# A change to a kernel

A Trainium2 kernel in Tile. Each change is traced through the code before it is run; then its result is given, and at the end why.

## The inputs

From the reference program:

~~~python
kernel_name = 'mk_hybrid_d1_jaxref_r8_bd9ab5'
~~~

The reference program's inputs, by name, type and shape:

~~~text
L0_attn_a_x: float32 [4, 1024, 256]
L0_attn_a_lora_start_indices: int32 [4]
L0_attn_a_Wq: float32 [256, 256]
L0_attn_a_Aq: float32 [4, 16, 256]
L0_attn_a_Bq: float32 [4, 256, 16]
L0_attn_a_Wk: float32 [256, 256]
L0_attn_a_Ak: float32 [4, 16, 256]
L0_attn_a_Bk: float32 [4, 256, 16]
L0_attn_a_Wv: float32 [256, 256]
L0_attn_a_Av: float32 [4, 16, 256]
L0_attn_a_Bv: float32 [4, 256, 16]
L0_attn_a_Wo: float32 [256, 256]
L0_attn_a_Ao: float32 [4, 16, 256]
L0_attn_a_Bo: float32 [4, 256, 16]
L0_attn_b_w_in: float32 [256, 1288]
L0_attn_b_conv_w: float32 [768, 4]
L0_attn_b_conv_b: float32 [768]
L0_attn_b_dt_bias: float32 [8]
L0_attn_b_A_log: float32 [8]
L0_attn_b_D: float32 [8]
L0_attn_b_norm_w: float32 [512]
L0_attn_b_w_out: float32 [512, 256]
L0_ffn_Wr: float32 [256, 4]
L0_ffn_br: float32 [4]
L0_ffn_Wg: float32 [4, 256, 1024]
L0_ffn_Wu: float32 [4, 256, 1024]
L0_ffn_Wd: float32 [4, 1024, 256]
~~~

## The kernel

This version passes the check below. Parts that the changes do not touch are left out, as marked.

~~~python
import math
from contextlib import ExitStack
from itertools import chain, count
import numpy as np
import concourse.bass as bass
import concourse.tile as tile
from concourse import mybir
from concourse._compat import with_exitstack
F32 = mybir.dt.float32
F32R = mybir.dt.float32r
I32 = mybir.dt.int32
AF = mybir.ActivationFunctionType
ALU = mybir.AluOpType
AX = mybir.AxisListType
P = 128
NB, SEQ, D = 4, 1024, 256
NBLK = SEQ // P
NH, DK = 16, 16
HG = NH // 4
NLORA, RANK = 4, 16
LR = NLORA * RANK
NE, DFF = 4, 1024
DIN, DST, DCONV, NMH, HD = 512, 128, 4, 8, 64
NCC = (DIN + 2 * DST) // P
EPS = 1e-5
MASKED = -1e30
TB = 512
NTOK = NB * SEQ
W_ROW = 2 * D + 2
FT = 256
NT = NTOK // FT + NE - 1
REG = NTOK + FT
OOB = 1 << 24
def bcast(ap, axis, n):
    a = ap.unsqueeze(axis)
    shape = list(a.shape)
    shape[axis] = n
    return a.to_broadcast(shape)
@with_exitstack
def hybrid_block(ctx: ExitStack, tc: tile.TileContext, t, out: bass.AP):
    nc = tc.nc
    keep = ctx.enter_context(tc.tile_pool(name="keep", bufs=1))
    psum_now = {}
    def psum_pool(name, two, one):
        pool = tc.tile_pool(name=name, bufs=1, space=bass.MemoryType.PSUM)
        psum_now.update(two=two, one=one)
        return pool
    def ps2(name):
        return psum_now["pool"].tile([P, 2, 512], F32, tag="two", name=name, bufs=psum_now["two"])
    def ps1(name):
        return psum_now["pool"].tile([P, 512], F32, tag="one", name=name, bufs=psum_now["one"])
    mats = keep.tile([P, 2, P], F32, tag="mats", name="mats")
    nc.sync.dma_start(mats, t["mats"].rearrange("m p c -> p m c"))
    ident, tri = mats[:, 0, :], mats[:, 1, :]
    ones = keep.tile([P, P], F32, tag="ones", name="ones")
    nc.vector.memset(ones, 1.0)
    wr = keep.tile([P, 2, NE], F32, tag="wr", name="wr")
    br = keep.tile([P, NE], F32, tag="br", name="br")
    nc.gpsimd.dma_start(wr, t["Wr"].rearrange("(k p) e -> p k e", p=P))
    nc.gpsimd.dma_start(br, t["br"].partition_broadcast(P))
    def counted(shape, pattern, name, base=0, by_partition=0):
        i = keep.tile([P, *shape], I32, tag=f"{name}_i", name=f"{name}_i")
        nc.gpsimd.iota(i, pattern=pattern, base=base, channel_multiplier=by_partition)
        f = keep.tile([P, *shape], F32, tag=name, name=name)
        nc.vector.tensor_copy(f, i)
        return f
    rank = counted([NE], [[-1, NE]], "rank", base=NE)
    region = counted([NE], [[REG, NE]], "region", base=-1)
    which = counted([NE], [[1, NE]], "which")
    tile_no = counted([NT], [[1, NT]], "tile_no")
    in_tile = counted([NT, FT // P], [[0, NT], [P, FT // P]], "in_tile", by_partition=1)
    token_no = keep.tile([P, NTOK // P], I32, tag="token_no", name="token_no")
    nc.gpsimd.iota(token_no, pattern=[[P, NTOK // P]], base=0, channel_multiplier=1)
    goes_on = keep.tile([P, NE, 4], F32, tag="goes_on", name="goes_on")
    nc.vector.memset(goes_on, 1.0)
    nc.vector.memset(goes_on[:, :, 0:1], 0.0)
    def evacuate(n, dst, src):
        if n % 2:
            nc.scalar.copy(dst, src)
        else:
            nc.vector.tensor_copy(dst, src)
    def rsqrt(v, name):
        n = v.shape[1]
        bits = keep.tile([P, n], I32, tag=f"rs_bits{n}", name=f"rs_bits_{name}", bufs=2)
        y = bits.bitcast(F32)
        u = keep.tile([P, n], F32, tag=f"rs_u{n}", name=f"rs_u_{name}", bufs=2)
        nc.vector.tensor_single_scalar(bits, v.bitcast(I32), 1, op=ALU.logical_shift_right)
        nc.vector.tensor_scalar(bits, bits, -1.0, float(0x5F3759DF), op0=ALU.mult, op1=ALU.add)
        for i in range(3):
            nc.vector.tensor_tensor(u, y, y, ALU.mult)
            nc.vector.scalar_tensor_tensor(u, u, -0.5, v, op0=ALU.mult, op1=ALU.mult)
            nc.vector.scalar_tensor_tensor(v if i == 2 else y, u, 1.5, y, op0=ALU.add, op1=ALU.mult)
    def silu2(dst, src, t):
        nc.scalar.activation(t, src, AF.Tanh, scale=0.5)
        nc.vector.scalar_tensor_tensor(dst, t, 1.0, src, op0=ALU.add, op1=ALU.mult)
    def layernorm(pool, xs, xln, name):
        n = xs.shape[1]
        stats = pool.tile([P, n, 6], F32, tag="ln_stats", name=f"stats_{name}", bufs=2)
        mv = pool.tile([P, n, 2], F32, tag="ln_mv", name=f"mv_{name}", bufs=2)
        rstd = pool.tile([P, n], F32, tag="ln_rstd", name=f"rstd_{name}", bufs=2)
# ... lines 101 to 105 left out
        shift = pool.tile([P, n], F32, tag="ln_shift", name=f"shift_{name}", bufs=2)
        nc.vector.scalar_tensor_tensor(shift, mv[:, :, 0], -1.0, rstd, op0=ALU.mult, op1=ALU.mult)
        for i in range(n):
            nc.scalar.activation(
                xln[:, i, :], xs[:, i, :], AF.Identity, bias=shift[:, i : i + 1], scale=rstd[:, i : i + 1]
            )
    def transposed(xln, dst, name):
        for k in range(2):
            pt = ps1(f"xT_{name}_{k}")
            for i in range(4):
                nc.tensor.transpose(pt[:, i * P : (i + 1) * P], xln[:, i, k * P : (k + 1) * P], ident)
            evacuate(k, dst[:, k, :], pt)
    sorted_rows = tc.dram_tile([NE * REG, W_ROW], F32, name="sorted_rows")
    x_mid = tc.dram_tile([NTOK, D], F32, name="x_mid")
    blank = keep.tile([P, W_ROW // 2], F32, tag="blank", name="blank")
    nc.vector.memset(blank, 0.0)
    def fill():
        for r in range(0, NE * REG, 1024):
            nc.sync.dma_start(
                sorted_rows[r : r + 1024, :].rearrange("(p i) (h w) -> p (i h) w", p=P, h=2), bcast(blank, 1, 16)
            )
            yield
    def apart(write):
        tc.declare_no_dep(write.ins, group=counts["group"], reason="rows of its own")
        tc.add_to_no_dep_group(counts["group"], write.ins)
        counts["writes"].append(write.ins.name)
    def after_writes(gather):
        for written in counts["writes"]:
            tc.add_manual_dep(
                gather.ins,
                written,
                mybir.DependencyInfo(mybir.DependencyClass.Sync, mybir.DependencyReason.DATA),
                reason="its rows",
            )
    def small(shape, tag, name, dtype=F32, bufs=2):
        return keep.tile([P, *shape], dtype, tag=tag, name=f"{tag}_{name}", bufs=bufs)
    def new_rows(name):
        return rows_from["pool"].tile([P, 4, W_ROW], F32, tag="rows", name=f"rows_{name}", bufs=rows_from["bufs"])
    rows_from = {}
    counts = {}
    def reset_counts(name):
        counts.update(group=f"rows_{name}", writes=[])
        for what, tag in (("now", "count"), ("done", "done")):
            counts[what] = small([NE], tag, name)
            nc.vector.memset(counts[what], 0.0)
    def send(rows, tok0, name):
        for _ in send_parts(rows, tok0, name):
            pass
    def send_parts(rows, tok0, name):
        xln = rows[:, :, 0:D]
# ... lines 156 to 179 left out
        nc.vector.reciprocal(rows[:, :, 2 * D], total)
        nc.vector.tensor_copy(rows[:, :, 2 * D + 1].bitcast(I32), token_no[:, tok0 // P : tok0 // P + 4])
        yield
        pc = ps1(f"rank_{name}")
        flat = chosen.rearrange("p n e -> p (n e)")
        nc.tensor.matmul(pc[:, 0 : 4 * NE], tri, flat, start=True, stop=True)
        nc.tensor.matmul(pc[:, 4 * NE : 8 * NE], ones, flat, start=True, stop=True)
        within = pc[:, 0 : 4 * NE].rearrange("p (n e) -> p n e", e=NE)
        blocks = pc[:, 4 * NE : 8 * NE].rearrange("p (n e) -> p e n", e=NE)
        before, now = counts["now"], small([NE], "count", name)
        run = small([NE, 4], "run", name)
        per = small([NE, 4], "per", name)
# ... lines 192 to 199 left out
        )
        nc.vector.tensor_tensor(now, before, run[:, :, 3], ALU.add)
        counts["now"] = now
        nc.vector.tensor_tensor(run, run, per, ALU.subtract)
        place = small([4, NE], "place", name)
# ... lines 205 to 209 left out
        slot = small([4], "slot", name)
        nc.vector.tensor_reduce(slot, place, axis=AX.X, op=ALU.add)
        slot_i = small([4], "slot_i", name, I32)
        nc.vector.tensor_copy(slot_i, slot)
        for i in range(4):
            apart(
                nc.gpsimd.indirect_dma_start(
                    out=sorted_rows,
                    out_offset=bass.IndirectOffsetOnAxis(ap=slot_i[:, i : i + 1], axis=0),
                    in_=rows[:, i, :],
                    in_offset=None,
                )
            )
    def tile_table(name, n_tiles, last):
        cnt, done = counts["now"], counts["done"]
        n_i = small([NE], "n_i", name, I32)
        n_t = small([NE], "n_t", name)
        nc.vector.tensor_single_scalar(n_t, cnt, float(FT - 1 if last else 0), op=ALU.add)
        nc.vector.tensor_copy(n_i, n_t)
        nc.vector.tensor_single_scalar(n_i, n_i, FT.bit_length() - 1, op=ALU.logical_shift_right)
        nc.vector.tensor_copy(n_t, n_i)
        nc.vector.tensor_tensor(n_t, n_t, done, ALU.subtract)
        end = small([NE], "end", name)
        nc.vector.tensor_tensor_scan(end, ones[:, 0:NE], n_t, 0.0, op0=ALU.mult, op1=ALU.add)
        first = small([NE], "first", name)
        nc.vector.tensor_tensor(first, end, n_t, ALU.subtract)
        def table(tag):
            return small([NT, NE], tag, name, bufs=1)[:, 0:n_tiles, :]
        tiles = bcast(tile_no[:, 0:n_tiles], 2, NE)
        is_in, j, part = table("is_in"), table("j"), table("part")
        nc.vector.tensor_tensor(is_in, tiles, bcast(end, 1, n_tiles), ALU.is_lt)
        nc.vector.tensor_tensor(j, tiles, bcast(first, 1, n_tiles), ALU.subtract)
        nc.vector.tensor_single_scalar(part, j, 0.0, op=ALU.is_ge)
        nc.vector.tensor_tensor(is_in, is_in, part, ALU.mult)
        nc.vector.tensor_tensor(j, j, bcast(done, 1, n_tiles), ALU.add)
        nc.vector.tensor_single_scalar(j, j, float(FT), op=ALU.mult)
        def summed(value, tag):
            r = small([NT], tag, name)[:, 0:n_tiles]
            nc.vector.tensor_tensor(part, value, is_in, ALU.mult)
            nc.vector.tensor_reduce(r, part, axis=AX.X, op=ALU.add)
            return r
        expert = summed(bcast(which, 1, n_tiles), "expert")
        left = table("left")
        nc.vector.tensor_tensor(left, bcast(cnt, 1, n_tiles), j, ALU.subtract)
        limit = summed(left, "limit")
        nc.vector.tensor_tensor(left, j, bcast(region, 1, n_tiles), ALU.add)
        nc.vector.tensor_single_scalar(left, left, 1.0, op=ALU.add)
        row = summed(left, "row")
        steer = small([2, NT], "steer", name, I32)
        nc.vector.tensor_copy(steer[:, 0, 0:n_tiles], expert)
        nc.vector.tensor_copy(steer[:, 1, 0:n_tiles], row)
        over = small([NT, FT // P], "over", name, bufs=1)[:, 0:n_tiles, :]
        nc.vector.tensor_tensor(over, in_tile[:, 0:n_tiles, :], bcast(limit, 2, FT // P), ALU.is_ge)
        nc.vector.tensor_single_scalar(over, over, float(OOB), op=ALU.mult)
        over_i = small([NT, FT // P], "over_i", name, I32)
        nc.vector.tensor_copy(over_i[:, 0:n_tiles, :], over)
        if not last:
            taken, now = small([NE], "taken", name), small([NE], "done", name)
            nc.vector.tensor_scalar(taken, first, -1.0, float(n_tiles), op0=ALU.mult, op1=ALU.add)
            nc.vector.tensor_single_scalar(taken, taken, 0.0, op=ALU.max)
            nc.vector.tensor_tensor(taken, taken, n_t, ALU.min)
            nc.vector.tensor_tensor(now, done, taken, ALU.add)
            counts["done"] = now
            return steer, None, over_i
        slots = small([NT, FT // P], "slots", name, bufs=1)[:, 0:n_tiles, :]
        slots_i = small([NT, FT // P], "slots_i", name, I32, bufs=1)
        nc.vector.tensor_tensor(slots, in_tile[:, 0:n_tiles, :], bcast(row, 2, FT // P), ALU.add)
        nc.vector.tensor_tensor(slots_i[:, 0:n_tiles, :], slots, over, ALU.add)
        return steer, slots_i, over_i
    pf = ctx.enter_context(tc.tile_pool(name="ffn", bufs=1))
    ffn_bufs = dict(t_rows=2, t_xT=2, t_h=4, t_to=2)
    w_places, w_taken = [(pf, 3)] * 3, count()
    def ffn_tile(n, table, dst, name):
        steer, slots, over = table
        def mine(shape, tag, name, dtype=F32):
            return pf.tile([P, *shape], dtype, tag=tag, name=f"{tag}_{name}", bufs=ffn_bufs[tag])
        def weight(shape, which):
            pool, bufs = w_places[next(w_taken) % len(w_places)]
            return pool.tile([P, *shape], F32, tag="t_w", name=f"t_{which}_{name}", bufs=bufs)
        rows = mine([FT // P, W_ROW], "t_rows", name)
        e = nc.sync.value_load(steer[0:1, 0, n : n + 1], min_val=0, max_val=NE - 1)
        if slots is None:
            row = nc.sync.value_load(steer[0:1, 1, n : n + 1], min_val=0, max_val=NE * REG - FT)
            after_writes(nc.sync.dma_start(rows, sorted_rows[bass.ds(row, FT), :].rearrange("(i p) w -> p i w", p=P)))
        else:
            nc.gpsimd.memset(rows, 0.0)
            for i in range(FT // P):
                after_writes(
                    nc.gpsimd.indirect_dma_start(
                        out=rows[:, i, :],
                        out_offset=None,
                        in_=sorted_rows,
                        in_offset=bass.IndirectOffsetOnAxis(ap=slots[:, n, i : i + 1], axis=0),
                        bounds_check=NE * REG - 1,
                        oob_is_err=False,
                    )
                )
        w = {}
        for which in ("Wg", "Wu"):
            w[which] = weight([2, DFF], which)
            nc.sync.dma_start(
                w[which], t[which].rearrange("e d f -> (e d) f")[bass.ds(e * D, D), :].rearrange("(k p) f -> p k f", p=P)
            )
        yield
        pt = ps1(f"xT_{name}").rearrange("p (k i c) -> p k i c", k=2, i=2)
        for i in range(FT // P):
            for k in range(2):
                nc.tensor.transpose(pt[:, k, i, :], rows[:, i, k * P : (k + 1) * P], ident)
        xT = mine([2, FT], "t_xT", name)
        nc.vector.tensor_copy(xT.rearrange("p k (i c) -> p k i c", i=2), pt)
        yield
        wd = weight([DFF // P, D], "Wd")
        nc.sync.dma_start(
            wd, t["Wd"].rearrange("e f d -> (e f) d")[bass.ds(e * DFF, DFF), :].rearrange("(f p) d -> p f d", p=P)
        )
        hs = []
        for q in range(DFF // P // 2):
            gu = ps2(f"gu_{name}_{q}").rearrange("p f (w c) -> p f w c", w=2)
            for i in range(2):
                f = 2 * q + i
                for j, which in enumerate(("Wg", "Wu")):
                    for k in range(2):
                        nc.tensor.matmul(
                            gu[:, i, j, :], w[which][:, k, f * P : (f + 1) * P], xT[:, k, :], start=(k == 0), stop=(k == 1)
                        )
            h = mine([2, FT], "t_h", f"{name}_{q}")
            silu2(h, gu[:, :, 0, :], h)
            nc.vector.scalar_tensor_tensor(h, h, 0.5, gu[:, :, 1, :], op0=ALU.mult, op1=ALU.mult)
            hs.append(h)
            yield
        xo = rows[:, :, D : 2 * D]
        to = mine([FT // P], "t_to", name, I32)
        nc.gpsimd.tensor_tensor(to, rows[:, :, 2 * D + 1].bitcast(I32), over[:, n, :], ALU.add)
        for i in range(FT // P):
            y = ps1(f"y_{name}_{i}")[:, 0:D]
            for f in range(DFF // P):
                nc.tensor.matmul(
                    y,
                    hs[f // 2][:, f % 2, i * P : (i + 1) * P],
                    wd[:, f, :],
                    start=(f == 0),
                    stop=(f == DFF // P - 1),
                )
            nc.vector.scalar_tensor_tensor(
                xo[:, i, :], y, rows[:, i, 2 * D : 2 * D + 1], xo[:, i, :], op0=ALU.mult, op1=ALU.add
            )
            nc.gpsimd.indirect_dma_start(
                out=dst,
                out_offset=bass.IndirectOffsetOnAxis(ap=to[:, i : i + 1], axis=0),
                in_=xo[:, i, :],
                in_offset=None,
                bounds_check=NTOK - 1,
                oob_is_err=False,
            )
            yield
    def full_tiles(n):
        return max(0, -(-(n - NE * (FT - 1)) // FT))
    def one_by_one(n_tiles, dst, name):
        table = tile_table(name, n_tiles, last=False)
        tiles = [ffn_tile(n, table, dst, f"{name}_{n}") for n in range(n_tiles)]
        if tiles:
            next(tiles[0])
            yield
            yield
            yield
        for now, after in zip(tiles, [*tiles[1:], iter(())]):
            for q in range(1 + DFF // P // 2):
                next(now)
                if q == DFF // P // 2:
                    next(after, None)
                yield
            for _ in range(FT // P):
                next(now)
                yield
    def ffn_some(n_tiles, dst, name):
        yield from in_turn(n_tiles, tile_table(name, n_tiles, last=False), dst, name)
    def in_turn(n_tiles, table, dst, name):
        tiles = [ffn_tile(n, table, dst, f"{name}_{n}") for n in range(n_tiles)]
        next(tiles[0])
        yield
        next(tiles[0])
        for now, after in zip(tiles, [*tiles[1:], iter(())]):
            for q in range(DFF // P // 2):
                yield
                next(now)
                if q == 0:
                    next(after, None)
            next(after, None)
            for _ in range(FT // P):
                yield
                next(now)
    def ffn_rest(n_tiles, dst, name):
        yield from in_turn(n_tiles, tile_table(name, n_tiles, last=True), dst, name)
    def attention(pa):
        def loaded(shape, tag, src, engine, dtype=F32):
            w = pa.tile(shape, dtype, tag=tag, name=tag)
            engine.dma_start(w, src)
            return w
        starts_i = loaded([LR, NLORA], "starts_i", t["starts"].partition_broadcast(LR), nc.scalar, I32)
        owner = loaded([LR, 1], "owner", t["owner"], nc.scalar)
        bt_qkv = loaded([LR, HG, 3, 64], "bt_qkv", t["b_qkv"], nc.scalar)
        a_qkv = loaded([LR, 3, D], "a_qkv", t["a_qkv"], nc.scalar)
        rope = amats = bt_o = a_o = wo = None
        def load_more():
            nonlocal rope, amats, bt_o, a_o, wo
            rope = loaded([P, NBLK, 2, DK], "rope", t["rope"].rearrange("(n p) w e -> p n w e", p=P), nc.sync)
            amats = loaded([P, P], "amats", t["amats"][0], nc.sync)
            bt_o = loaded([LR, D], "bt_o", t["b_o"], nc.sync)
            a_o = loaded([LR, D], "a_o", t["a_o"], nc.sync)
            wo = loaded([P, 2, D], "wo", t["w_o"].rearrange("(k p) o -> p k o", p=P), nc.sync)
        starts = pa.tile([LR, NLORA], F32, tag="starts", name="starts")
        nc.vector.tensor_copy(starts, starts_i)
        below = pa.tile([LR, NB, NLORA], F32, tag="below", name="below")
        for b in range(NB):
            nc.vector.tensor_single_scalar(below[:, b, :], starts, float(b), op=ALU.is_le)
        ids = pa.tile([LR, NB], F32, tag="ids", name="ids")
        nc.vector.tensor_reduce(ids, below, axis=AX.X, op=ALU.add)
        nc.vector.tensor_scalar(ids, ids, -1.0, 0.0, op0=ALU.add, op1=ALU.max)
        msk = pa.tile([LR, NB], F32, tag="msk", name="msk")
        nc.vector.tensor_scalar(msk, ids, owner[:, 0:1], None, op0=ALU.is_equal)
        sels = []
        for p in range(2):
            w = pa.tile([P, P], F32, tag="sel", name=f"sel_{p}", bufs=2)
            nc.gpsimd.memset(w, 0.0)
            for a in range(2):
                nc.gpsimd.memset(w[64 * a + 32 * p : 64 * a + 32 * p + 2, :], 1.0)
            r = pa.tile([P, P], F32R, tag="sel_r", name=f"sel_r_{p}", bufs=2)
            nc.vector.tensor_copy(r, w)
            sels.append(r)
        vs = []
        for i in range(3):
            v = pa.tile([P, NBLK, 3 * (DK + 1) + 32], F32, tag=f"v{i}", name=f"v{i}")
            nc.gpsimd.memset(v, 0.0)
            nc.vector.memset(v[:, :, DK : 4 * (DK + 1) : DK + 1], 1.0)
            vs.append(v)
        mm = pa.tile([P, 4, P], F32, tag="mm", name="mm")
        nc.gpsimd.memset(mm, 0.0)
        dens = tc.dram_tile([NB * HG * 2, 4 * 512], F32, name="dens")
        def merge(b, weff):
            btm = pa.tile([LR, HG, 3, 64], F32, tag="btm", name=f"btm_{b}")
            nc.vector.tensor_scalar_mul(btm, bt_qkv, msk[:, b : b + 1])
            for k in range(2):
                pm = ps2(f"merge_{b}_{k}")
                for h in range(2):
                    for w in range(3):
                        nc.tensor.matmul(
                            pm[:, h, 0:384].rearrange("p (c w e) -> p c w e", c=2, w=3)[:, :, w, :],
                            a_qkv[:, w, k * P : (k + 1) * P],
                            btm[:, 2 * h : 2 * h + 2, w, :],
                            start=True,
                            stop=True,
                        )
                nc.vector.tensor_tensor(
# ... lines 463 to 466 left out
                )
            return weff
        def merge_o(b):
            btmo = pa.tile([LR, D], F32, tag="btmo", name=f"btmo_{b}")
            nc.vector.tensor_scalar_mul(btmo, bt_o, msk[:, b : b + 1])
            weffo = pa.tile([P, 2, D], F32, tag="weffo", name=f"weffo_{b}")
            pm = ps1(f"mergeo_{b}").rearrange("p (k o) -> p k o", k=2)
            for k in range(2):
                nc.tensor.matmul(pm[:, k, :], a_o[:, k * P : (k + 1) * P], btmo, start=True, stop=True)
            nc.vector.tensor_tensor(weffo, pm, wo, ALU.add)
            return weffo
        class Batch:
            pass
        batches = {}
        def begin(b):
            B = batches[b] = Batch()
            B.xT = pa.tile([P, 2, SEQ], F32, tag="xT", name=f"xT_{b}")
            B.o = [pa.tile([P, SEQ], F32, tag="o", name=f"o_{b}_{k}", bufs=3) for k in range(2)]
            for g in range(2):
                other = b == 0 and g == 1
                xln = pa.tile([P, 4, D], F32, tag="pe" if other else "x", name=f"x_{b}_{g}", bufs=4 if other else 1)
                nc.sync.dma_start(xln, t["x"][b, g * TB : (g + 1) * TB].rearrange("(n p) d -> p n d", p=P))
                if g == 0:
                    weff = pa.tile([P, 2, HG * 192], F32, tag="weff", name=f"weff_{b}")
                    nc.sync.dma_start(weff, t["w_qkv"].rearrange("(k p) o -> p k o", p=P))
                if b == 0:
                    yield
# ... lines 494 to 499 left out
        def finish(b, g):
            B = batches[b]
            rows = new_rows(f"a{b}_{g}")
            nc.sync.dma_start(
                rows[:, :, D : 2 * D], t["x"][b, g * TB : (g + 1) * TB].rearrange("(n p) d -> p n d", p=P)
            )
# ... lines 506 to 516 left out
            yield
            yield from send_parts(rows, b * SEQ + g * TB, f"a{b}_{g}")
            yield
        def one_of_two(name):
            return ps2(name)[:, 0, :]
        one_now = one_of_two
        class Heads:
            def __init__(self, n):
                self.n, self.b, self.c = n, n // HG, n % HG
                self.name = f"{self.b}_{self.c}"
                self.v = vs[n % 3]
                self.q, self.k, self.mneg, self.qtok, self.ktok = {}, {}, {}, {}, {}
                self.mx = None
            def project(self, bp, by=nc.gpsimd):
# ... lines 531 to 547 left out
                qk = pa.tile([P, 2, 8, DK], F32, tag="qk", name=f"qk_{name}", bufs=2)
                nc.scalar.copy(qk.rearrange("p n j e -> p n (j e)"), pp[:, :, 0:128])
                t1 = pa.tile([P, 2, 8, DK], F32, tag="rope1", name=f"rope1_{name}", bufs=2)
                t2 = pa.tile([P, 2, 8, DK], F32, tag="rope2", name=f"rope2_{name}")
# ... lines 552 to 561 left out
                for which, (tag, his, los) in enumerate((("qtok", (0, 3), (1, 2)), ("ktok", (0, 2), (1, 3)))):
                    w = pa.tile([P, 2, 4, 4, DK], F32, tag=tag, name=f"{tag}_{name}", bufs=2 + 2 * which)
# ... lines 564 to 572 left out
            def turn(self, half, which, p):
                src, dst = ((self.qtok, self.q), (self.ktok, self.k))[which]
                pt = one_now(f"turn_{self.name}_{half}_{which}_{p}")
                for i in range(4):
                    nc.tensor.transpose(
                        pt[:, i * P : (i + 1) * P],
                        src[2 * half + i // 2][:, i % 2, 2 * p : 2 * p + 2].rearrange("p j w e -> p (j w e)"),
                        ident,
                    )
                tag = "qk"[which] + "s"
                dst[p, half] = pa.tile([P, 512], F32R, tag=tag, name=f"{tag}_{self.name}_{half}_{p}", bufs=8)
                nc.scalar.copy(dst[p, half], pt)
            def piece(self, u):
                if u in (2, 3, 6, 7):
                    self.project(u % 4 - 2 + u // 6 * 2)
                elif u in (4, 5):
                    self.turn(0, 0, u - 4)
                elif u in (8, 9):
                    self.turn(0, 1, u - 8)
                elif u in (12, 13):
                    for p in range(2):
                        self.turn(1, u - 12, p)
            def maxima(self, qb, h):
                if self.mx is None:
                    self.mx = pa.tile([P, NBLK, 4, 2], F32, tag="mx", name=f"mx_{self.name}", bufs=2)
                keys = (qb + 1) * P
                w = min(512, keys - 512 * h)
                for p in range(2):
                    sc = ps2(f"s1_{self.name}_{qb}_{h}_{p}")
                    for a in range(2):
                        r = slice(64 * a, 64 * a + 64)
                        nc.tensor.matmul(
                            sc[:, a, 0:w],
                            self.q[p, qb // 4][r, qb % 4 * P : (qb % 4 + 1) * P],
                            self.k[p, h][r, 0:w],
                            start=True,
                            stop=True,
                        )
                    if 512 * h + w == keys:
                        nc.vector.tensor_tensor(sc[:, :, w - P : w], sc[:, :, w - P : w], bcast(amats, 1, 2), ALU.add)
                    nc.vector.tensor_reduce(self.mx[:, qb, 2 * p : 2 * p + 2, h], sc[:, :, 0:w], axis=AX.X, op=ALU.max)
            def negated(self, qt):
                neg = pa.tile([P, 4, 4], F32, tag="neg", name=f"neg_{self.name}_{qt}", bufs=2)
                if qt == 0:
                    nc.vector.tensor_single_scalar(neg, self.mx[:, 0:4, :, 0], -1.0, op=ALU.mult)
                else:
                    nc.vector.tensor_reduce(neg, self.mx[:, 4:8, :, :], axis=AX.X, op=ALU.max, negate=True)
                neg4 = neg.rearrange("p n (q a) -> p n a q", q=2)
                mm4 = mm.rearrange("p n (a q r) -> p n a q r", a=2, q=2)
# ... lines 622 to 628 left out
                self.mneg[qt] = pa.tile([P, 512], F32R, tag="mneg", name=f"mneg_{self.name}_{qt}", bufs=3)
                nc.vector.tensor_copy(self.mneg[qt], pt)
            def exps(self, qt, kc):
                off = max(0, kc * P - qt * 512)
                pes = []
                for p in range(2):
# ... lines 635 to 645 left out
                    pe = pa.tile([P, 2, 512], F32, tag="pe", name=f"pe_{self.name}_{qt}_{kc}_{p}", bufs=4)
# ... lines 647 to 652 left out
                    pes.append(pe)
                return off, pes
            def weigh(self, qt, kc, off, pes):
                nkc = 4 * (qt + 1)
                if kc == 0:
                    self.acc = psum_now["pool"].tile([P, 512], F32, tag="acc", name=f"acc_{self.name}_{qt}", bufs=1)
# ... lines 659 to 668 left out
            def divide(self, qt):
                B, name, n = batches[self.b], f"{self.name}_{qt}", 2 * self.n + qt
                cols = slice(qt * 512, (qt + 1) * 512)
                raw = pa.tile([P, 512], F32, tag="raw", name=f"raw_{name}")
                nc.vector.tensor_copy(raw, self.acc)
                den = pa.tile([P, DK], F32, tag="den", name=f"den_{name}", bufs=2)
                for j in range(4):
                    nc.sync.dma_start(
                        den[32 * j : 32 * j + 32, :], raw[32 * j + DK : 32 * j + DK + 1, :].rearrange("o (s e) -> o s e", e=DK)
                    )
                r0 = 64 * (self.c % 2)
                for j in range(4):
                    nc.sync.dma_start(
                        B.o[self.c // 2][r0 + 16 * j : r0 + 16 * j + 16, cols], raw[32 * j : 32 * j + DK, :]
                    )
                nc.vector.reciprocal(den, den)
                nc.sync.dma_start(dens[n].rearrange("(p e) -> p e", e=DK), den)
                if self.c % 2 == 0:
                    B.inv = getattr(B, "inv", {})
                    B.inv[qt] = pa.tile([P, 512], F32, tag="inv", name=f"inv_{name}", bufs=2)
                for j in range(4):
                    nc.sync.dma_start(
                        B.inv[qt][r0 + 16 * j : r0 + 16 * j + 16, :],
                        dens[n, j * 512 : (j + 1) * 512].partition_broadcast(DK),
# ... lines 693 to 699 left out
        def look(H, u):
            qb, h = first_pass[u]
            H.maxima(qb, h)
            if (qb, h) == (3, 0):
                H.negated(0)
            if u == len(first_pass) - 1:
                H.negated(1)
        first = begin(0)
        next(first)
        load_more()
        next(first)
        next(first)
        next(first)
        H, after = heads[0], heads[1]
        H.project(0)
        H.project(1, nc.vector)
        for _ in first:
            pass
        for which in range(2):
            for p in range(2):
                H.turn(0, which, p)
        beside = [
            lambda: H.project(2),
            lambda: H.project(3, nc.vector),
            lambda: after.project(0),
            lambda: [H.turn(1, w, p) for w in range(2) for p in range(2)],
            lambda: after.project(1),
            lambda: [after.turn(0, 0, p) for p in range(2)],
            lambda: after.project(2),
            lambda: [after.turn(0, 1, p) for p in range(2)],
            lambda: after.project(3),
            lambda: [after.turn(1, 0, p) for p in range(2)],
            lambda: [after.turn(1, 1, p) for p in range(2)],
            lambda: None,
        ]
# ... lines 735 to 738 left out
        late = None
        starting, sending, tiles, n_done = iter(()), iter(()), fill(), 0
        def stage(n_halves):
            nonlocal n_done
            n_tiles = full_tiles(n_halves * TB) - n_done
            n_done += n_tiles
            return one_by_one(n_tiles, x_mid, f"f1_{n_halves}")
        for n, H in enumerate(heads):
            after = heads[n + 1] if n + 1 < len(heads) else None
            then = heads[n + 2] if n + 2 < len(heads) else None
            for u, (qt, kc) in enumerate(second_pass):
                if after:
                    if n and u < 2:
                        after.piece(12 + u)
                    look(after, u)
                off, pes = H.exps(qt, kc)
                if late:
# ... lines 756 to 763 left out
                if H.c == 1 and H.b + 1 < NB and u == 8:
                    starting = begin(H.b + 1)
                next(starting, None)
                next(sending, None)
                if u not in (2, 3, 6, 7):
                    next(tiles, None)
                if H.c == 0 and n and u == 9:
                    for _ in tiles:
                        pass
                    tiles = stage(2 * H.b)
        late[0].weigh(*late[1:])
        for _ in sending:
            pass
        sending = finish(NB - 1, 1)
        next(sending)
        for _ in tiles:
            pass
        last = stage(2 * NB - 1)
        next(last)
        for n_pieces in (3, 1, 2, 1, 1):
            next(sending)
            for _ in range(n_pieces):
                next(last)
        for _ in chain(sending, last):
            pass
        return n_done
    reset_counts("f1")
    rows_from.update(bufs=1)
    with tc.tile_pool(name="attn", bufs=1) as pa, psum_pool("psum_a", 3, 1) as psum_now["pool"]:
# ... lines 793 to 795 left out
    more_w = ctx.enter_context(tc.tile_pool(name="ffn_w", bufs=1))
    w_places += [(more_w, 2)] * 2
    rest = ffn_rest(NT - n_done, x_mid, "f1")
    next(rest)
    pb = ctx.enter_context(tc.tile_pool(name="phase_b", bufs=1))
    rows_from.update(pool=pb, bufs=1)
    def work(name, tag, bufs):
        return pb.tile([P, 512], F32, tag=tag, name=name, bufs=bufs)
    w_in = pb.tile([P, 2, 2 * DIN + 2 * DST + NMH], F32, tag="w_in", name="w_in")
    nc.sync.dma_start(w_in, t["w_in"].rearrange("(k p) o -> p k o", p=P))
    w_out = pb.tile([P, DIN // P, D], F32, tag="w_out", name="w_out")
    nc.sync.dma_start(w_out, t["w_out"].rearrange("(k p) o -> p k o", p=P))
    norm_w = pb.tile([P, DIN // P], F32, tag="norm_w", name="norm_w")
    conv_w = pb.tile([P, NCC, DCONV], F32, tag="conv_w", name="conv_w")
    conv_b = pb.tile([P, NCC], F32, tag="conv_b", name="conv_b")
    heads = pb.tile([P, 3, NMH], F32, tag="heads", name="heads")
    nc.sync.dma_start(conv_w, t["conv_w"].rearrange("(c p) k -> p c k", p=P))
    with nc.allow_non_contiguous_dma(reason="a few per-channel scalars"):
        nc.sync.dma_start(norm_w, t["norm_w"].rearrange("(k p) -> p k", p=P))
        nc.sync.dma_start(conv_b, t["conv_b"].rearrange("(c p) -> p c", p=P))
    for i, name in enumerate(("dt_bias", "A_log", "D")):
        nc.sync.dma_start(heads[:, i, :], t[name].partition_broadcast(P))
    nc.vector.tensor_single_scalar(conv_w, conv_w, 0.5, op=ALU.mult)
    nc.vector.tensor_single_scalar(conv_b, conv_b, 0.5, op=ALU.mult)
    dt_bias, skip = heads[:, 0, :], heads[:, 2, :]
    a_of = pb.tile([P, 2, NMH], F32, tag="a_of", name="a_of")
# ... lines 822 to 825 left out
    own_h = pb.tile([P, NMH], F32, tag="own_h", name="own_h")
    own_n = pb.tile([P, 4], F32, tag="own_n", name="own_n")
# ... lines 828 to 831 left out
    by_l = pb.tile([P, NMH, P], F32R, tag="by_l", name="by_l")
    by_s = pb.tile([P, 4, P], F32R, tag="by_s", name="by_s")
    nc.vector.tensor_copy(by_l[64:P], bcast(own_h[64:P], 2, P))
    nc.vector.tensor_copy(by_s[0:64], bcast(own_n[0:64], 2, P))
    ident_r = pb.tile([P, P], F32R, tag="ident_r", name="ident_r")
    nc.vector.tensor_copy(ident_r, ident)
    later = pb.tile([P, P], F32, tag="gm", name="later", bufs=2)
    nc.sync.dma_start(later, t["amats"][1])
    later_r = pb.tile([P, 4, P], F32R, tag="later_r", name="later_r")
    nc.vector.tensor_copy(later_r, bcast(later, 1, 4))
# ... lines 842 to 860 left out
    def per_head(w):
        return w.rearrange("p (h e) -> p h e", h=NMH)
    class Half:
        def __init__(self, b, g):
            self.b, self.g, self.name = b, g, f"m{b}_{g}"
            self.tok0 = b * SEQ + g * TB
            self.xc, self.zs, self.m, self.tok = [], [], {}, {}
        def load(self):
            name = self.name
            self.xs = pb.tile([P, 4, D], F32, tag="xs", name=f"xs_{name}", bufs=3)
            nc.sync.dma_start(self.xs, x_mid[self.tok0 : self.tok0 + TB, :].rearrange("(n p) d -> p n d", p=P))
            xln = pb.tile([P, 4, D], F32, tag="xln", name=f"xln_{name}")
            layernorm(pb, self.xs, xln, name)
            yield
            self.xT = pb.tile([P, 2, TB], F32, tag="xT_b", name=f"xT_{name}")
            transposed(xln, self.xT, name)
            nc.gpsimd.tensor_tensor(self.xs, self.xs, xln, ALU.add)
            yield
        def channels(self, cc):
            name = f"{self.name}_{cc}"
            if cc == 4 and self.g == 0:
                carries[self.b] = pb.tile([P, NCC, DCONV - 1], F32, tag="carry", name=f"carry_{self.b}", bufs=NB)
# ... lines 883 to 889 left out
            raw = pb.tile([P, DCONV - 1 + TB], F32, tag="xbc", name=f"raw_{name}", bufs=2)
# ... lines 891 to 905 left out
        def gate(self, i):
            pz = ps1(f"z_{self.name}_{i}")
            for k in range(2):
                nc.tensor.matmul(
                    pz, self.xT[:, k, i * P : (i + 1) * P], w_in[:, k, 0:DIN], start=(k == 0), stop=(k == 1)
                )
            z = work(f"z_{self.name}_{i}", "z", 8)
            silu2(z, pz, z)
            self.zs.append(z)
# ... lines 915 to 931 left out
        def sums(self):
            name, dt = self.name, self.dt
            a = pb.tile([P, 4, 4, NMH], F32, tag="a", name=f"a_{name}")
# ... lines 935 to 939 left out
            pc = ps1(f"cs_{name}")
            nc.tensor.matmul(pc[:, 0:P], af, tri, start=True, stop=True)
            nc.tensor.matmul(pc[:, P : P + 32], tri, af[:, 0:32], start=True, stop=True)
            nc.tensor.matmul(pc[:, P + 32 : P + 64], ones, af[:, 0:32], start=True, stop=True)
            parts = pb.tile([P, P], F32, tag="parts", name=f"parts_{name}")
            nc.vector.tensor_copy(parts.bitcast(F32R), pc[:, 0:P])
# ... lines 946 to 958 left out
        def front(self):
            yield from self.load()
            self.steps()
            yield
            for cc in (4, 5, 0, 1, 2, 3):
                self.channels(cc)
                yield
            for i in range(4):
                self.gate(i)
                yield
            self.sums()
            yield
        def decays(self, i):
# ... lines 972 to 974 left out
            for h in range(2):
                nc.tensor.matmul(pm[:, h, :], by_s[:, i, :], by_l[:, 4 * h : 4 * h + 4, :], start=True, stop=False)
                nc.tensor.matmul(pm[:, h, :], ident_r, later_r, start=False, stop=True)
            pg = ps1(f"g_{n}")
            nc.tensor.matmul(pg[:, 0:P], self.B[:, tok], self.C[:, tok], start=True, stop=True)
            m = pb.tile([P, NMH, P], F32, tag="m", name=f"m_{n}", bufs=2)
            nc.scalar.activation(m.rearrange("p (a h) l -> p a (h l)", a=2), pm, AF.Exp)
            gm = pb.tile([P, P], F32, tag="gm", name=f"gm_{n}", bufs=2)
# ... lines 983 to 985 left out
        def tokens(self, i):
# ... lines 987 to 996 left out
            if self.goes_on(i):
# ... lines 998 to 1001 left out
                bt = pb.tile([P, P], F32, tag="bt", name=f"bt_{n}", bufs=2)
# ... lines 1003 to 1005 left out
        def goes_on(self, i):
            return not (self.g == 1 and i == 3)
        def prepare(self, i):
            self.decays(i)
            self.tokens(i)
        def chunk(self, i):
# ... lines 1012 to 1014 left out
            xh, xdt, xdr, bt = self.tok[i]
            if state is not None:
                po = ps1(f"yo_{n}")
                nc.tensor.matmul(po, self.C[:, tok], state, start=True, stop=True)
                off = work(f"yoff_{n}", "yoff", 1)
                nc.vector.tensor_tensor(per_head(off), per_head(po), bcast(self.ecs[:, 0, i, :], 2, HD), ALU.mult)
                nc.gpsimd.tensor_tensor(xh, xh, off, ALU.add)
            if self.goes_on(i):
                pst = ps1(f"st_{n}")
                nc.tensor.matmul(pst, bt, xdr, start=True, stop=True)
                new = pb.tile([P, DIN], F32, tag="state", name=f"state_{n}", bufs=NB + 1)
                if state is None:
                    nc.vector.tensor_copy(new, pst)
                else:
# ... lines 1029 to 1032 left out
            for h in range(NMH):
                nc.tensor.matmul(
                    py[:, h * HD : (h + 1) * HD], m[:, h, :], xdt[:, h * HD : (h + 1) * HD], start=True, stop=True
                )
            z = self.zs[i]
# ... lines 1038 to 1058 left out
        def back(self):
            for i in range(4):
                self.project(i)
                yield
            yield from send_parts(self.rows, self.tok0, self.name)
            yield
        @property
        def B(self):
            return self.xc[0]
        @property
        def C(self):
            return self.xc[1]
    for _ in rest:
        pass
    reset_counts("f2")
    halves = [Half(b, g) for g in range(2) for b in range(NB)]
    for _ in halves[0].front():
        pass
    halves[0].prepare(0)
    plan = (
# ... lines 1079 to 1083 left out
    y_out = out.rearrange("b s d -> (b s) d")
    back = iter(())
    tiles, coming, n_done = iter(()), iter(()), 0
    for n, H in enumerate(halves):
        after = halves[n + 1] if n + 1 < len(halves) else None
        front = after.front() if after else iter(())
        for i in range(4):
            if i < 3:
                H.prepare(i + 1)
            for step in plan[i]:
                if step == i:
                    H.chunk(i)
                elif step == "s":
                    n_tiles = full_tiles(n * TB) - n_done
                    n_done += n_tiles
                    if n_tiles:
                        coming = ffn_some(n_tiles, y_out, f"f2_{n}")
                        next(coming)
                else:
                    next({"b": back, "f": front, "t": tiles}[step], None)
            if i == 3 and after:
                after.prepare(0)
        tiles, back = chain(tiles, coming), H.back()
        coming = iter(())
    for _ in range(8):
        next(back, None)
        next(tiles, None)
        next(tiles, None)
    for _ in tiles:
        pass
    for _ in ffn_rest(NT - n_done, y_out, "f2"):
        pass
def _constants():
    p = np.arange(P)
# ... lines 1118 to 1124 left out
    rope = np.stack([np.stack([cos, cos], -1), np.stack([-sin, sin], -1)], 1).reshape(SEQ, 2, DK)
    return {
        "mats": np.stack([ident, tri]),
        "amats": np.stack([neg, neg.T, sel]).astype(np.float32),
# ... lines 1129 to 1131 left out
def kernel(**inputs):
# ... lines 1133 to 1135 left out
    at, mb, ff = "L0_attn_a_", "L0_attn_b_", "L0_ffn_"
# ... lines 1137 to 1159 left out
    t = {
        k[3:]: nc.dram_tensor(k, v.shape, mybir.dt.from_np(v.dtype), kind="ExternalInput").ap()
        for k, v in arrays.items()
    }
    out = nc.dram_tensor("out_y", (NB, SEQ, D), F32, kind="ExternalOutput").ap()
# ... lines 1165 to 1169 left out
~~~

## The check

Each version is built for the chip and then run in the instruction-level simulator with its race detector on. The run must end, and the outputs must be finite and agree with the reference within bounds. A version can fail by a data race, a semaphore race, a deadlock, NaN or inf, wrong values, a read of memory that it has not written, or a refusal by the build. The simulator fills memory that was never written with NaN and refuses most reads of bytes that still belong to an earlier tile. Tile gives a tile its slot at its first write; tiles of one tag take their slots in the order in which the code first writes them, while other ready work may be reordered; a deadlock over slots is found when the kernel is built.

## Change 1, to the kernel above

~~~diff
--- before.py
+++ after.py
@@ -275,6 +275,9 @@
         slots_i = small([NT, FT // P], "slots_i", name, I32, bufs=1)
         nc.vector.tensor_tensor(slots, in_tile[:, 0:n_tiles, :], bcast(row, 2, FT // P), ALU.add)
         nc.vector.tensor_tensor(slots_i[:, 0:n_tiles, :], slots, over, ALU.add)
+        left_i = small([1], "left_i", name, I32)
+        nc.vector.tensor_copy(left_i, end[:, NE - 1 :])
+        counts["left"] = left_i
         return steer, slots_i, over_i
     pf = ctx.enter_context(tc.tile_pool(name="ffn", bufs=1))
     ffn_bufs = dict(t_rows=2, t_xT=2, t_h=4, t_to=2)
@@ -384,22 +387,38 @@
     def ffn_some(n_tiles, dst, name):
         yield from in_turn(n_tiles, tile_table(name, n_tiles, last=False), dst, name)
     def in_turn(n_tiles, table, dst, name):
-        tiles = [ffn_tile(n, table, dst, f"{name}_{n}") for n in range(n_tiles)]
+        yield from in_turn_of([ffn_tile(n, table, dst, f"{name}_{n}") for n in range(n_tiles)], iter(()))
+    def in_turn_of(tiles, last):
         next(tiles[0])
         yield
         next(tiles[0])
-        for now, after in zip(tiles, [*tiles[1:], iter(())]):
+        for now, after in zip(tiles, [*tiles[1:], last]):
             for q in range(DFF // P // 2):
                 yield
                 next(now)
                 if q == 0:
                     next(after, None)
-            next(after, None)
+            if after is not last:
+                next(after)
             for _ in range(FT // P):
                 yield
                 next(now)
     def ffn_rest(n_tiles, dst, name):
-        yield from in_turn(n_tiles, tile_table(name, n_tiles, last=True), dst, name)
+        table = tile_table(name, n_tiles, last=True)
+        n_sure = n_tiles - (NE - 1)
+        tiles = [ffn_tile(n, table, dst, f"{name}_{n}") for n in range(n_tiles)]
+        yield from in_turn_of(tiles[: n_sure], tiles[n_sure])
+        engines = [mybir.EngineType.PE, mybir.EngineType.Activation, mybir.EngineType.DVE, mybir.EngineType.Pool, mybir.EngineType.SP]
+        left = nc.values_load(counts["left"][0:1, 0:1], engines=engines, min_val=0, max_val=NT)
+        def go_on(n):
+            if n < n_tiles:
+                with tc.If(left > n):
+                    for _ in tiles[n]:
+                        pass
+                    if n + 1 < n_tiles:
+                        next(tiles[n + 1])
+                    go_on(n + 1)
+        go_on(n_sure)
     def attention(pa):
         def loaded(shape, tag, src, engine, dtype=F32):
             w = pa.tile(shape, dtype, tag=tag, name=tag)
~~~

### Trace

1. The diff, hunk by hunk.
- Hunk 1 (`tile_table`, last=True only): new keep tile `left_i` [P,1] I32, tag "left_i", bufs 2, written by VectorE from `end[:, NE - 1 :]`; stored in `counts["left"]`.
- Hunk 2a: `in_turn` delegates to `in_turn_of(tiles, last)`; the second `next(after)` is skipped when `after is last`. Touches tags t_rows (2 slots), t_w, t_xT, t_h, t_to, PSUM "one" and "two".
- Hunk 2b: `ffn_rest` runs `n_tiles - 3` tiles unconditionally, loads `left` into five engines, and runs the last three tiles in nested `tc.If` blocks.

2. Numbers. NT = 4096/256 + 3 = 19. `full_tiles(n)` = ceil((n − 1020)/256). The last `stage(7)` gives full_tiles(3584) = ceil(2564/256) = 11. Phase B reaches n = 7, also 11 tiles issued. In both calls of `ffn_rest`, n_tiles = 8 and n_sure = 5. Tiles 0–4 are sure, and tiles 5, 6, 7 sit in `If(left > 5)`, `If(left > 6)`, `If(left > 7)`. `tiles[5]` exists.

3. Is `left` the right count? `end` is the running sum over experts of `n_t` = ceil(cnt/256) − done, so `end[:, 3]` is the number of tiles still owed. The counts sum to 4096, so the ceilings sum to between 16 and 19. Is `done` exactly 11? `taken` = min(max(n_tiles − first, 0), n_t) sums to n_tiles whenever enough full tiles exist, and `full_tiles` is the lower bound for that. So left lies in 5..8, inside `max_val=NT`. A tile n ≥ left has `is_in` = 0 for every expert, so limit = 0 and `over` = OOB on every row. Its gathers and scatters were already dropped by `bounds_check`. Skipping it changes no row of `dst`, and every owed tile n < left passes its test. `end` is written by the scan before the copy. The copy is an F32 to I32 conversion of a small integer on VectorE, like `n_i`.

4. `left_i` lifetime. Two tiles are made (f1, f2) on two slots. `counts["left"]` is read at the end of the generator, and for f1 that is in `for _ in rest`, before any other last=True table. `reset_counts` uses `update` and does not drop the key. The read gets the tile its own table wrote.

5. `in_turn` with `last = iter(())`. On the final trip `after is last`, so `next(after, None)` at q == 0 does nothing and the second call is skipped. On other trips `next(after)` runs the second segment of a fresh tile, which ends in a yield. `ffn_some` therefore issues the same stream as before.

6. Segments of `ffn_tile`: A (`value_load`, memset, gathers, Wg, Wu), B (transposes, xT), four C (wd in the first), two D. That is eight yields. For tile 4, `after` is tile 5: A5 is issued at q == 0 outside any If, B5 is not. Inside `If(left > 5)`, `for _ in tiles[5]` runs B, C, D, then A6 is issued, then the nested If. Tile 7 has no successor (`8 < 8` is false). Every generator is drained at trace time, in order.

7. Do slots suffice across the If boundary? After `w_places += [(more_w, 2)] * 2` the cycle is pf, pf, pf, more_w, more_w, so weight k reuses the slot of weight k − 5. The call order in the sure loop is Wg0, Wu0, Wd0, Wg1, Wu1, Wd1 and so on, because C0 of a tile precedes A of the next. Wg5 takes the slot of Wu3 and Wu5 that of Wd3, both finished by D3, outside the If. Inside If5, Wd5 replaces Wg4 (done), Wg6 replaces Wu4, Wu6 replaces Wd4. In If6, Wd6 replaces Wg5, Wg7 replaces Wu5 and Wu7 replaces Wd5, all read in full within If5's own part. In If7, Wd7 replaces Wg6. No write needs a slot whose reader lies deeper in the nest.
- t_rows, 2 slots: rows5 replaces rows3, and rows6 replaces rows4, whose scatters are issued before the If. rows7 replaces rows5, scattered in If5.
- t_h: four tiles on four slots per ffn tile, freed by its D segments. t_xT and t_to use one tile per ffn tile on two slots.
- PSUM "one" and "two" tiles are written and read within one If level. The phase B pool counts are in left-out lines.

8. Skipped branch: is anything read that only the branch writes? With left = 5, rows5, Wg5 and Wu5 are loaded and never read, which is harmless. Registers `e` for tile 5 are loaded on SyncE outside the If and used for `wd` inside it, so they are defined on that path. Tile 6's `e` is loaded in If5 and used in If6, nested below. After the f1 nest the code reads `x_mid`; its 4096 rows come from the 11 tiles issued before and the owed tiles only (step 3). Later f2 tiles write their t_rows, t_w, t_h and t_xT slots afresh before reading them: t_rows by DMA in `ffn_some`, by memset and gather in the rest. No stale read follows from the printed lines.

9. Ordering at the edges. An If block is scheduled as one discrete unit, and outside instructions are not interleaved with it. Scatters into `x_mid` inside the nest and the `xs` loads after it name the same DRAM tile, a tracked dependency. DMA completion is not issue order, so this edge depends on that tracking covering the branch. The Trainium skill page "DMA: Bandwidth & Descriptors" states that only the completion semaphore orders a DMA after another.

10. The manual edges. `after_writes` adds Sync edges from each gather to `counts["writes"]`. Gathers of tiles 6 and 7 now sit inside an If while the writes are outside it. For f1 the list is still f1's, since `reset_counts("f2")` follows `for _ in rest`. Those scatters were already waited for by the gathers of tiles 0–5 on the same GpSimd issuing path, before the If, so the rows have landed. The reverse hazard is f2's scatters into `sorted_rows` against f1's gathers inside the nest; these come after the whole block in trace order and on the same tracked tile.

11. Engines. The branch uses TensorE, ScalarE (`silu2`), VectorE, GpSimd (memset, indirect DMA, `to`) and SyncE. All five are in `engines`, so each can test `left`. The source is one I32 element in SBUF at partition 0, as for `steer`. Generators close properly: `go_on` is a plain function, so no yield falls inside an open If, and the phase B setup code traced after `next(rest)` lies outside it.

12. Weighing. The count is exact, the skipped tiles were no-ops, the slot rotation has no cycle, and no read depends on a skipped write. What remains is builder handling of tiles written outside an If and last read inside it (rows5, Wg5, Wu5) and of the manual edges into the block; the printed lines show no fault there. The riskiest new access is B5 reading rows5 inside the If after a gather issued outside; `next(after, None)` at q == 0 writes it unconditionally beforehand. The forecast is a pass, with a build refusal or slot deadlock as the residual risk.

Verdict before the run: it passes the check (chance of passing: 66 in 100).

### Result

The version deadlocked.

~~~text
DeadlockException: Deadlock detected!
Tile t_rows_f1_7_12861 (needed by I-12771, BassTileConditionalBlock from kernel.py::415) is waiting for a slot of tag 't_rows' of pool 'ffn' (bufs=2); all of that tag's slots are held by t_rows_f1_5_12558, t_rows_f1_6_12750.
If the tiles on a line above must be live at the same time, raise bufs= for their tag or give some of them another tag.
  line 1184, in kernel: with tile.TileContext(nc) as tc:
~~~

## Trying a fix

The message says that `t_rows_f1_7` finds both `t_rows` slots held by `t_rows_f1_5` and `t_rows_f1_6`. `tiles[n_sure]` is started before the first If, and `next(tiles[n + 1])` starts each next tile in the If that encloses its readers. Tile 5's rows, written outside, stay held until If(left > 5) ends; tile 6's, written inside that, until If(left > 6) ends. Tile 7's first write lies inside both: three live tiles, `bufs=2`. Weights slip alike: after 33 earlier weights, Wg5 and Wu5 are numbers 48 and 49, both in `more_w` with two slots, and number 53, Wd6, needs one there. More row buffers alone would leave that. A repair must keep every tile's life inside one If; separate blocks cover rows and weights at once.

~~~diff
--- before.py
+++ after.py
@@ -408,16 +408,11 @@
         n_sure = n_tiles - (NE - 1)
         tiles = [ffn_tile(n, table, dst, f"{name}_{n}") for n in range(n_tiles)]
-        yield from in_turn_of(tiles[: n_sure], tiles[n_sure])
+        yield from in_turn_of(tiles[: n_sure], iter(()))
         engines = [mybir.EngineType.PE, mybir.EngineType.Activation, mybir.EngineType.DVE, mybir.EngineType.Pool, mybir.EngineType.SP]
         left = nc.values_load(counts["left"][0:1, 0:1], engines=engines, min_val=0, max_val=NT)
-        def go_on(n):
-            if n < n_tiles:
-                with tc.If(left > n):
-                    for _ in tiles[n]:
-                        pass
-                    if n + 1 < n_tiles:
-                        next(tiles[n + 1])
-                    go_on(n + 1)
-        go_on(n_sure)
+        for n in range(n_sure, n_tiles):
+            with tc.If(left > n):
+                for _ in tiles[n]:
+                    pass
     def attention(pa):
         def loaded(shape, tag, src, engine, dtype=F32):
~~~

Each of tiles 5, 6 and 7 now takes and frees its rows, weights and work tiles within its own block, so no tile is held across a branch and two row slots and the 3 + 2 weight slots are enough. The skipped work is unchanged. Remaining risks are waits on slots last used in a branch that may be skipped, the manual edges from gathers inside a block, and PSUM counts in left-out lines. A pass is somewhat likelier than not. Chance of passing: 68 in 100.

The patched version passed the check.

The run confirms that the two row slots are enough once each late tile lives in one block; the weight count was tested by no run alone, and the patched version was not run on a chip. The patch cures the fault and keeps the skipping, but gives up the loads issued ahead for tiles 5, 6 and 7. "A repair must keep every tile's life inside one If": crossing is allowed where the slots suffice. "The skipped work is unchanged": the loads of the first tile not owed are now skipped too, tile 5's when `left` is 5, tile 6's when it is 6 and tile 7's when it is 7. "No tile is held across a branch" holds only for the tiles that `ffn_tile` takes: the table tiles `steer`, `slots_i` and `over_i` are written before the blocks, read in them and held across them.

## Why change 1 failed

The deciding rule is Tile's, and the message bears it out: a `tc.If` block is scheduled as one unit, so a tile written outside it and read inside keeps its slot until the whole block ends, not until its last read. In the original kernel no If surrounded these lines, and each row slot came free after its scatters.

On a chip. The build stops while the instructions are being ordered, so no program exists and nothing reaches a chip.

The trace in hindsight. Step 7 went wrong: "rows7 replaces rows5, scattered in If5." It assumed that a slot comes free at the tile's last read, even inside a block. Step 9 stated that an If block "is scheduled as one discrete unit" but never applied this to slots.

The same error makes "Wd6 replaces Wg5, Wg7 replaces Wu5" false: Wg5 and Wu5 are written outside the nest and held through it. "Wd7 replaces Wg6" is false too, since Wg6 is written before `If(left > 6)` and `If(left > 7)` lies inside that block. By this count a second deadlock, over weights, was likely; no run shows it, and the patched version lacks it. Step 12's "the slot rotation has no cycle" is therefore false. It named rows5, Wg5 and Wu5 as a risk without counting them, so "the printed lines show no fault there" is false as well.

To carry over. When a change puts pipelined tiles into `tc.If` blocks, above all nested ones, count every tile written outside a block and read inside it as live until that whole block ends. That count, plus the tiles live at once inside, must at the least fit the `bufs` of the tag in each pool.
